# PSUM placement of the set-up intermediates and the ordering of the early score matmuls in a hand-synchronised graph-attention layer

A Trainium2 kernel in raw Bass, reviewed for correctness before it was run.

## The reference

~~~python
import numpy as np
import jax
import jax.numpy as jnp
def _softmax(x, axis=-1):
    return jax.nn.softmax(x, axis=axis)
def _gelu(x):
    return jax.nn.gelu(x, approximate=True)
def _silu(x):
    return jax.nn.silu(x)
def _sigmoid(x):
    return jax.nn.sigmoid(x)
def _layernorm(x, axis=-1, eps=1e-05):
    m = jnp.mean(x, axis=axis, keepdims=True)
    v = jnp.var(x, axis=axis, keepdims=True)
    return (x - m) / jnp.sqrt(v + eps)
def _scatter_add(tgt, idx, src, axis=0):
    return tgt.at[idx].add(src)
def _segment_sum(src, seg, n):
    return jax.ops.segment_sum(src, seg, n)
kernel_name = 'mk_adj_resnorm_d1_adj_r2_044b35'
def setup_inputs(seed: int=0):
    np.random.seed(seed)
    _w = jnp.asarray
    def _rec_inputs():
        import jax
        import jax.numpy as jnp
        _gk = jax.random.key(seed)
        x = -0.0005207 + 1.001 * jax.random.normal(jax.random.fold_in(_gk, 1), (4096, 128), jnp.float32)
        _a = jax.random.bernoulli(jax.random.fold_in(_gk, 2), 0.00390625, (4096, 4096))
        adj = _a.astype(jnp.int32)
        return (x, adj)
    x, adj = _rec_inputs()
    def _L0_gnn_setup():
        import jax, jax.numpy as jnp
        import numpy as np
        N = 4096
        IN_F = 128
        OUT_F = 128
        ALPHA = 0.2
        NEG_INF = -1000000000000.0
        def _xavier(key, shape, gain=1.414):
            fan_in, fan_out = (shape[0], shape[1])
            bound = gain * np.sqrt(6.0 / (fan_in + fan_out))
            return jax.random.uniform(key, shape, jnp.float32, -bound, bound)
        key = jax.random.key(seed)
        k1, k2, k3, k4 = jax.random.split(key, 4)
        inp = jax.random.normal(k1, (N, IN_F), jnp.float32)
        adj = jax.random.randint(k2, (N, N), 0, 2, jnp.int32)
        W = _xavier(k3, (IN_F, OUT_F))
        a = _xavier(k4, (2 * OUT_F, 1))
        return {'inp': inp, 'adj': adj, 'W': W, 'a': a}
    _L0_gnn_all = _L0_gnn_setup()
    _L0_gnn_in = {k: v for k, v in _L0_gnn_all.items() if k in ('W', 'a')}
    del _L0_gnn_all
    return {'x': x, 'adj': adj, 'L0_gnn_W': _L0_gnn_in['W'], 'L0_gnn_a': _L0_gnn_in['a']}
def reference(x, adj, L0_gnn_W, L0_gnn_a):
    import jax
    import jax.numpy as jnp
    def _L0_gnn_ref(inp, adj, W, a):
        import jax, jax.numpy as jnp
        import numpy as np
        N = 4096
        IN_F = 128
        OUT_F = 128
        ALPHA = 0.2
        NEG_INF = -1000000000000.0
        def _xavier(key, shape, gain=1.414):
            fan_in, fan_out = (shape[0], shape[1])
            bound = gain * np.sqrt(6.0 / (fan_in + fan_out))
            return jax.random.uniform(key, shape, jnp.float32, -bound, bound)
        h = inp @ W
        a1 = a[:OUT_F, 0]
        a2 = a[OUT_F:, 0]
        s1 = h @ a1
        s2 = h @ a2
        e = jax.nn.leaky_relu(s1[:, None] + s2[None, :], negative_slope=ALPHA)
        att = jnp.where(adj > 0, e, NEG_INF)
        att = jax.nn.softmax(att, axis=1)
        h_prime = att @ h
        return jax.nn.elu(h_prime)
    x = _layernorm(x + _L0_gnn_ref(x, adj, L0_gnn_W, L0_gnn_a), axis=-1)
    return x
_drawn_inputs = setup_inputs
def setup_inputs(seed=0):
    import zlib
    import numpy as np
    out = dict(_drawn_inputs(seed))
    spreads = {}
    factors = {}
    for name, (base, spread) in spreads.items():
        noise = np.random.default_rng([zlib.crc32(name.encode()), seed]).standard_normal(out[name].shape)
        drawn = base * np.exp(spread * noise) if base else spread * noise
        out[name] = jnp.asarray(drawn.astype(out[name].dtype))
    for name, factor in factors.items():
        out[name] = (out[name] * factor).astype(out[name].dtype)
    return out
~~~

## The kernel before

This version failed with a data race:

~~~text
PsumBankConflict: PSUM bank conflict (core 0): DVE READ(ps) and the earlier PE WRITE(ps) both use PSUM bank 1, partitions 0-31, and nothing orders them: the earlier instruction is PE instruction #41 and engine DVE is only synchronized with PE instructions through #37. Two engines may not access one 2048-byte PSUM bank within the same 32-partition quadrant at the same time, reads included and whether or not their bytes overlap (here partitions 0-127 on PE and 0-127 on DVE): the bank is one single-ported RAM per partition and the hardware does not arbitrate. On trn2 the NEFF runs to completion and NRT reports TRAINIUM_NC_ERROR_TYPE_PSUM_COLLISION (NRT_EXEC_COMPLETED_WITH_ERR, code 1004), a colliding read can return corrupted data and a colliding Activation or DVE write is mostly dropped; measured for every pairing of a PE write, an Activation read or write and a DVE read or write in one block, clean across quadrants and across banks. Order the two with a semaphore wait, or put them on different banks. (neuron-cc's scheduler fences such pairs, in a pass concourse does not run; Tile serializes the accesses to each PSUM bank.)
Prior Instruction I-1330 :  PE Matmult out=[dt.float32@ps_set+768:[[4096, 128], [1, 128]]] in=[dt.float32@w_sb_set:[[128, 128], [1, 128]], dt.float32@xT_set+384:[[4096, 128], [1, 128]]] start_tensor_calc=True stop_tensor_calc=True tile_size=(128, 128) tile_position=(0, 0) 
[cut]
~~~

~~~python
from contextlib import ExitStack
import numpy as np
import concourse.bass as bass
from concourse import mybir
F32 = mybir.dt.float32
BF16 = mybir.dt.bfloat16
I32 = mybir.dt.int32
ALU = mybir.AluOpType
ACT = mybir.ActivationFunctionType
AX = mybir.AxisListType
P = 128
N = 4096
TILES = 8
ROWS = TILES * P
CHUNKS = N // ROWS
STEPS = N // P
PAIR = 2
UNITS = STEPS // PAIR
ADJ_RING = 4
BODY = ADJ_RING
TURNS = UNITS // BODY
MASK_RING = BODY
P_RING = PAIR * BODY
GROUP = 2
GROUPS = TILES // GROUP
GROUPED = 4
TOTALS_AT = 7
YW = P + 1
YS = 132
BANK = 512
SLOT = 256
ALPHA = 0.2
LIFT = 60.0
CUT = float(np.exp(np.float64(LIFT + 1.0)))
STEEP = 1.0e6
EPS = 1e-5
def gat_layer(nc, x_rows, x_cols, w_rows, w_cols, a_cols, identity, adj, out):
    with ExitStack() as ctx:
        def sb(name, shape, dt=F32):
            return ctx.enter_context(nc.sbuf_tensor(name, shape, dt))
        def sem(name):
            return ctx.enter_context(nc.semaphore(name))
        xT = sb("xT", [P, N])
        w_sb = sb("w_sb", [P, P])
        wT = sb("wT", [P, P])
        a_sb = sb("a_sb", [P, 2])
        ident = sb("ident", [P, P])
        ones_row = sb("ones_row", [1, P])
        ones_sq = sb("ones_sq", [P, P])
        wa = sb("wa", [P, 2])
        wa1_wide = sb("wa1_wide", [P, P])
        halves = sb("halves", [P, N // 2])
        table_junk = sb("table_junk", [P, 1])
        x_sum_wide = sb("x_sum_wide", [P, P])
        part_max = sb("part_max", [P, 1])
        top_one = sb("top_one", [1, 1])
        q_bias = sb("q_bias", [P, 1])
        f_bias = sb("f_bias", [P, 1])
        q = sb("q", [P, STEPS])
        f = sb("f", [P, STEPS])
        r = sb("r", [P, N])
        h_sum = sb("h_sum", [P, P])
        y = sb("y", [P, STEPS * YS])
        adj_ring = sb("adj_ring", [P, ADJ_RING, PAIR, ROWS], I32)
        mask_ring = sb("mask_ring", [P, MASK_RING, PAIR, ROWS], BF16)
        p_ring = sb("p_ring", [P, P_RING, ROWS])
        x_sb = sb("x_sb", [P, 2, ROWS])
        empty = sb("empty", [P, TILES])
        total = sb("total", [P, TILES])
        scale = sb("scale", [P, TILES])
        num = sb("num", [P, ROWS])
        exp_h = sb("exp_h", [P, ROWS])
        relu_h = sb("relu_h", [P, ROWS])
        elu_h = sb("elu_h", [P, ROWS])
        resid = sb("resid", [P, ROWS])
        stats = sb("stats", [P, TILES, 6])
        moments = sb("moments", [P, TILES, 2])
        eps_col = sb("eps_col", [P, 1])
        sigm_bias = sb("sigm_bias", [P, 1])
        std = sb("std", [P, TILES])
        rstd = sb("rstd", [P, TILES])
        res = sb("res", [P, 2, ROWS])
        ps = ctx.enter_context(nc.psum_tensor("ps", [P, 8 * BANK], F32))
        def acc(chunk):
            half = (chunk % 2) * 4 * BANK
            return ps[:, half:half + 4 * BANK].rearrange("p (n c) -> p n c", c=SLOT)
        def s1_ps(chunk):
            bank = 4 + 2 * (chunk % 2)
            return ps[:, bank * BANK:(bank + 2) * BANK]
        y3 = y[:, :].rearrange("p (t c) -> p t c", c=YS)
        wa_ps = acc(0)[:, 0, P:P + 2]
        s2_ps = acc(0)[:, 1, P:P + STEPS]
        top_ps = acc(0)[:, 2, P:P + 1]
        max_ps = acc(0)[0:1, 3, P:2 * P]
        hsum_ps = acc(1)[:, 0, P:2 * P]
        w_landed = sem("w_landed")
        xT_landed = [sem(f"xT_landed{c}") for c in range(CHUNKS)]
        adj_landed = [sem(f"adj_landed{s}") for s in range(ADJ_RING)]
        x_landed = [sem("x_landed0"), sem("x_landed1")]
        stored = [sem("stored0"), sem("stored1")]
        last_stored = sem("last_stored")
        consts_set = sem("consts_set")
        wa_summed = sem("wa_summed")
        wa_copied = sem("wa_copied")
        wa1_spread = sem("wa1_spread")
        xsum_done = sem("xsum_done")
        xsum_spread = sem("xsum_spread")
        s2_summed = sem("s2_summed")
        part_max_done = sem("part_max_done")
        max_turned = sem("max_turned")
        top_found = sem("top_found")
        top_spread = sem("top_spread")
        bias_ready = sem("bias_ready")
        qf_ready = sem("qf_ready")
        s1_summed = sem("s1_summed")
        r_raw = sem("r_raw")
        r_ready = sem("r_ready")
        hsum_summed = sem("hsum_summed")
        hsum_copied = sem("hsum_copied")
        h_summed = sem("h_summed")
        y_ready = sem("y_ready")
        first_mask = sem("first_mask")
        mask_ready = sem("mask_ready")
        p_ready = sem("p_ready")
        p_used = sem("p_used")
        last_sums = sem("last_sums")
        empty_found = sem("empty_found")
        total_done = sem("total_done")
        scale_ready = sem("scale_ready")
        num_ready = sem("num_ready")
        exp_ready = sem("exp_ready")
        relu_ready = sem("relu_ready")
        elu_ready = sem("elu_ready")
        resid_ready = sem("resid_ready")
        last_resid = sem("last_resid")
        stats_ready = sem("stats_ready")
        moments_ready = sem("moments_ready")
        std_ready = sem("std_ready")
        rstd_ready = sem("rstd_ready")
        res_ready = sem("res_ready")
        last_res_ready = sem("last_res_ready")
        block = ctx.enter_context(nc.Block())
        @block.sync
        def _(sp):
            for c in range(CHUNKS):
                sp.dma_start(xT[:, c * ROWS:(c + 1) * ROWS], x_cols[:, c * ROWS:(c + 1) * ROWS]).then_inc(xT_landed[c], 16)
            for s in range(ADJ_RING):
                sp.dma_start(adj_ring[:, s], adj[s]).then_inc(adj_landed[s], 16)
            with sp.Fori(1, CHUNKS * TURNS) as turn:
                for s in range(BODY):
                    sp.wait_ge(mask_ready, turn * BODY + (s - ADJ_RING + 1))
                    sp.dma_start(adj_ring[:, s], adj[bass.ds(turn * BODY + s, 1)].rearrange("u p k i -> p (u k) i")
                                 ).then_inc(adj_landed[s], 16)
            for half in range(2):
                cols = slice(half * ROWS // 2, (half + 1) * ROWS // 2)
                sp.wait_ge(last_res_ready, half + 1)
                sp.dma_start(out[CHUNKS - 1][:, cols], res[:, (CHUNKS - 1) % 2, cols]).then_inc(last_stored, 16)
            sp.wait_ge(last_stored, 32)
        @block.gpsimd
        def _(pool):
            for c in range(2):
                pool.dma_start(x_sb[:, c], x_rows[c]).then_inc(x_landed[c], 16)
            for c in range(CHUNKS):
                pool.wait_ge(xT_landed[c], 16)
            width = N // 2
            nc.gpsimd.tensor_tensor(halves[:, 0:width], xT[:, 0:width], xT[:, width:N], ALU.add).then_inc(xsum_done, 1)
            folds = 1
            while width > 1:
                width //= 2
                pool.wait_ge(xsum_done, folds)
                nc.gpsimd.tensor_tensor(halves[:, 0:width], halves[:, 0:width], halves[:, width:2 * width], ALU.add
                                        ).then_inc(xsum_done, 1)
                folds += 1
            pool.wait_ge(xsum_done, folds)
            pool.wait_ge(consts_set, 1)
            nc.gpsimd.tensor_scalar(x_sum_wide[:], ones_sq[:], halves[:, 0:1], None, ALU.mult).then_inc(xsum_spread, 1)
            for c in range(CHUNKS - 1):
                pool.wait_ge(elu_ready, c + 1)
                pool.wait_ge(x_landed[c % 2], 16 * (c // 2 + 1))
                if c >= 1:
                    pool.wait_ge(res_ready, c)
                nc.gpsimd.tensor_tensor(resid[:], elu_h[:], x_sb[:, c % 2], ALU.add).then_inc(resid_ready, 1)
                if c + 2 < CHUNKS:
                    pool.wait_ge(resid_ready, c + 1)
                    pool.dma_start(x_sb[:, c % 2], x_rows[c + 2]).then_inc(x_landed[c % 2], 16)
                pool.wait_ge(res_ready, c + 1)
                pool.dma_start(out[c], res[:, c % 2]).then_inc(stored[c % 2], 16)
            pool.wait_ge(stored[0], 32)
            pool.wait_ge(stored[1], 16)
        @block.scalar
        def _(act):
            act.dma_start(wT[:], w_cols).then_inc(w_landed, 16)
            act.dma_start(a_sb[:], a_cols).then_inc(w_landed, 16)
            act.dma_start(w_sb[:, 0:P], w_rows).then_inc(w_landed, 16)
            act.dma_start(ident[:], identity).then_inc(w_landed, 16)
            act.wait_ge(consts_set, 1)
            nc.scalar.activation(table_junk[:], eps_col[:], ACT.Exp)
            act.wait_ge(bias_ready, 2)
            nc.scalar.activation(q[:], s2_ps, ACT.Exp, bias=q_bias[:], scale=1.0 - ALPHA).then_inc(qf_ready, 1)
            nc.scalar.activation(f[:], s2_ps, ACT.Exp, bias=f_bias[:], scale=ALPHA).then_inc(qf_ready, 1)
            def make_r(c):
                act.wait_ge(s1_summed, c + 1)
                nc.scalar.activation(r[:, c * ROWS:(c + 1) * ROWS], s1_ps(c), ACT.Exp,
                                     bias=q_bias[:], scale=-(1.0 - ALPHA)).then_inc(r_raw, 1)
            make_r(0)
            make_r(1)
            def mask(s, landed, count=1):
                act.wait_ge(adj_landed[s], landed)
                nc.scalar.activation(mask_ring[:, s], adj_ring[:, s], ACT.Sigmoid,
                                     bias=sigm_bias[:], scale=STEEP).then_inc(mask_ready, count)
            def elu_parts(g, before, tiles):
                act.wait_ge(scale_ready, g + 1)
                act.wait_ge(num_ready, g + 1)
                if before:
                    act.wait_ge(elu_ready, before)
                for n in tiles:
                    cols = slice(n * P, (n + 1) * P)
                    e = nc.scalar.activation(exp_h[:, cols], num[:, cols], ACT.Exp, scale=scale[:, n:n + 1])
                e.then_inc(exp_ready, 1)
                for n in tiles:
                    cols = slice(n * P, (n + 1) * P)
                    e = nc.scalar.activation(relu_h[:, cols], num[:, cols], ACT.Relu, scale=scale[:, n:n + 1])
                e.then_inc(relu_ready, 1)
            def deviation(c, groups):
                act.wait_ge(moments_ready, groups)
                nc.scalar.activation(std[:], moments[:, :, 1], ACT.Sqrt, bias=eps_col[:]).then_inc(std_ready, 1)
            for c in range(CHUNKS):
                for s in range(BODY):
                    unit = c * UNITS + s
                    if unit == 0:
                        act.wait_ge(first_mask, 1)
                        continue
                    if unit >= MASK_RING:
                        act.wait_ge(p_ready, PAIR * (unit - MASK_RING + 1))
                    mask(s, 16 * (c * TURNS + 1), 2 if unit == 1 else 1)
                    if c >= 1 and s == 2:
                        elu_parts(c - 1, c - 1, range(TILES))
                    if c >= 1 and s == 3:
                        deviation(c - 1, c)
                with act.Fori(c * TURNS + 1, (c + 1) * TURNS) as turn:
                    for s in range(BODY):
                        act.wait_ge(p_ready, turn * (PAIR * BODY) + PAIR * (s - MASK_RING + 1))
                        mask(s, turn * 16 + 16)
                if c == 0:
                    make_r(2)
                    make_r(3)
            nc.scalar.activation(table_junk[:], eps_col[:], ACT.Exp)
            for g in range(GROUPS):
                elu_parts(CHUNKS - 1 + g, CHUNKS - 1, range(g * GROUP, (g + 1) * GROUP))
            nc.scalar.activation(table_junk[:], eps_col[:], ACT.Sqrt)
            deviation(CHUNKS - 1, CHUNKS - 1 + GROUPS)
        @block.vector
        def _(dve):
            nc.vector.memset(ones_row[:], 1.0)
            nc.vector.memset(ones_sq[:], 1.0)
            nc.vector.memset(sigm_bias[:], -0.5 * STEEP)
            nc.vector.memset(eps_col[:], EPS).then_inc(consts_set, 1)
            dve.wait_ge(wa_summed, 1)
            nc.vector.tensor_copy(wa[:], wa_ps).then_inc(wa_copied, 1)
            dve.wait_ge(wa_copied, 1)
            dve.wait_ge(consts_set, 1)
            nc.vector.tensor_scalar(wa1_wide[:], ones_sq[:], wa[:, 0:1], None, ALU.mult).then_inc(wa1_spread, 1)
            dve.wait_ge(s2_summed, 1)
            nc.vector.reduce_max(part_max[:], s2_ps, AX.X).then_inc(part_max_done, 1)
            dve.wait_ge(max_turned, 1)
            nc.vector.reduce_max(top_one[:], max_ps, AX.X).then_inc(top_found, 1)
            dve.wait_ge(top_spread, 1)
            nc.vector.tensor_scalar(q_bias[:], top_ps, -(1.0 - ALPHA), LIFT, ALU.mult, ALU.add).then_inc(bias_ready, 1)
            nc.vector.tensor_scalar(f_bias[:], top_ps, -ALPHA, None, ALU.mult).then_inc(bias_ready, 1)
            dve.wait_ge(adj_landed[0], 16)
            nc.vector.tensor_scalar(mask_ring[:, 0], adj_ring[:, 0], 0.0, None, ALU.is_gt).then_inc(first_mask, 1)
            def cut_r(c):
                cols = r[:, c * ROWS:(c + 1) * ROWS]
                dve.wait_ge(r_raw, c + 1)
                nc.vector.tensor_scalar(cols, cols, CUT, None, ALU.min).then_inc(r_ready, 1)
            def make_y(c):
                t = slice(c * TILES, (c + 1) * TILES)
                dve.wait_ge(h_summed, c + 1)
                dve.wait_ge(qf_ready, 2)
                nc.vector.tensor_tensor(y3[:, t, 0:P], acc(min(c, 1))[:, :, 0:P],
                                        f[:, t].unsqueeze(2).broadcast_to([P, TILES, P]), ALU.mult).then_inc(y_ready, 1)
                nc.vector.tensor_copy(y3[:, t, P], f[:, t]).then_inc(y_ready, 1)
            make_y(0)
            cut_r(0)
            def weigh(rows, k, q_col):
                m = mask_ring[:, (k // PAIR) % MASK_RING, k % PAIR]
                nc.vector.scalar_tensor_tensor(p_ring[:, k % P_RING], rows, q_col, m, ALU.max, ALU.mult).then_inc(p_ready, 1)
            def totals(c, g, before, tiles):
                a = acc(c)
                t = slice(tiles[0], tiles[-1] + 1)
                nc.vector.tensor_scalar(empty[:, t], a[:, t, P], 0.0, None, ALU.is_equal).then_inc(empty_found, 1)
                dve.wait_ge(empty_found, g + 1)
                nc.vector.scalar_tensor_tensor(total[:, t], empty[:, t], float(N), a[:, t, P], ALU.mult, ALU.add
                                               ).then_inc(total_done, 1)
                dve.wait_ge(total_done, g + 1)
                nc.vector.reciprocal(scale[:, t], total[:, t]).then_inc(scale_ready, 1)
                dve.wait_ge(hsum_copied, 1)
                if before:
                    dve.wait_ge(relu_ready, before)
                for n in tiles:
                    u = nc.vector.scalar_tensor_tensor(num[:, n * P:(n + 1) * P], h_sum[:], empty[:, n:n + 1], a[:, n, 0:P],
                                                       ALU.mult, ALU.add)
                u.then_inc(num_ready, 1)
            def elu(g, before, tiles):
                cols = slice(tiles[0] * P, (tiles[-1] + 1) * P)
                dve.wait_ge(exp_ready, g + 1)
                dve.wait_ge(relu_ready, g + 1)
                if before:
                    dve.wait_ge(resid_ready, before)
                nc.vector.scalar_tensor_tensor(elu_h[:, cols], exp_h[:, cols], 1.0, relu_h[:, cols], ALU.min, ALU.add
                                               ).then_inc(elu_ready, 1)
            def row_moments(g, tiles):
                for n in tiles:
                    u = nc.vector.bn_stats(stats[:, n], resid[:, n * P:(n + 1) * P])
                u.then_inc(stats_ready, 1)
                dve.wait_ge(stats_ready, g + 1)
                for n in tiles:
                    u = nc.vector.bn_aggr(moments[:, n], stats[:, n])
                u.then_inc(moments_ready, 1)
            def inverse_deviation(c):
                dve.wait_ge(std_ready, c + 1)
                nc.vector.reciprocal(rstd[:], std[:]).then_inc(rstd_ready, 1)
                dve.wait_ge(rstd_ready, c + 1)
            def normalise(c, tiles):
                for n in tiles:
                    cols = slice(n * P, (n + 1) * P)
                    u = nc.vector.tensor_scalar(res[:, c % 2, cols], resid[:, cols], moments[:, n, 0:1], rstd[:, n:n + 1],
                                                ALU.subtract, ALU.mult)
                return u
            for c in range(CHUNKS):
                rows = r[:, c * ROWS:(c + 1) * ROWS]
                dve.wait_ge(r_ready, c + 1)
                for k in range(PAIR * BODY):
                    step = c * STEPS + k
                    if step == 0:
                        dve.wait_ge(first_mask, 1)
                    elif step % PAIR == 0:
                        dve.wait_ge(mask_ready, step // PAIR + 1)
                    if step >= P_RING:
                        dve.wait_ge(p_used, step - P_RING + 1)
                    weigh(rows, k, q[:, k:k + 1])
                    if c == 0 and k in (2, 5, 7):
                        make_y((k + 1) // 3 + (k == 7))
                    if c == 0 and k == 7:
                        dve.wait_ge(hsum_summed, 1)
                        nc.vector.tensor_copy(h_sum[:], hsum_ps).then_inc(hsum_copied, 1)
                        cut_r(1)
                    if c >= 1 and k == TOTALS_AT:
                        dve.wait_ge(p_used, c * STEPS)
                        totals(c - 1, c - 1, c - 1, range(TILES))
                def turn_of_steps(turn, between):
                    for k in range(PAIR * BODY):
                        if k % PAIR == 0:
                            dve.wait_ge(mask_ready, turn * BODY + (c * UNITS + k // PAIR + 1))
                        dve.wait_ge(p_used, turn * (PAIR * BODY) + (c * STEPS + k - P_RING + 1))
                        weigh(rows, k, q[:, bass.ds(turn * (PAIR * BODY) + k, 1)])
                        if between:
                            between(k)
                def last_stages(k):
                    if k == 1:
                        elu(c - 1, c - 1, range(TILES))
                    if k == 4:
                        dve.wait_ge(resid_ready, c)
                        row_moments(c - 1, range(TILES))
                    if k == 6:
                        inverse_deviation(c - 1)
                        if c - 1 >= 2:
                            dve.wait_ge(stored[(c - 1) % 2], 16 * ((c - 1) // 2))
                        normalise(c - 1, range(TILES)).then_inc(res_ready, 1)
                if c >= 1:
                    turn_of_steps(1, last_stages)
                with dve.Fori(2 if c >= 1 else 1, TURNS) as turn:
                    turn_of_steps(turn, None)
                if c == 0:
                    cut_r(2)
                    cut_r(3)
            c = CHUNKS - 1
            def last_moments(g):
                tiles = range(g * GROUP, (g + 1) * GROUP)
                cols = slice(g * GROUP * P, (g + 1) * GROUP * P)
                elu(c + g, c, tiles)
                dve.wait_ge(elu_ready, c + g + 1)
                nc.vector.tensor_tensor(resid[:, cols], elu_h[:, cols], x_sb[:, c % 2, cols], ALU.add).then_inc(last_resid, 1)
                dve.wait_ge(last_resid, g + 1)
                row_moments(c + g, tiles)
            dve.wait_ge(x_landed[c % 2], 32)
            for g in range(GROUPS):
                dve.wait_ge(last_sums, g + 1)
                totals(c, c + g, c, range(g * GROUP, (g + 1) * GROUP))
                if g >= 1:
                    last_moments(g - 1)
            last_moments(GROUPS - 1)
            inverse_deviation(c)
            dve.wait_ge(stored[c % 2], 16)
            for half in range(2):
                normalise(c, range(half * TILES // 2, (half + 1) * TILES // 2)).then_inc(last_res_ready, 1)
        @block.tensor
        def _(pe):
            pe.wait_ge(w_landed, 64)
            nc.tensor.matmul(wa_ps, wT[:], a_sb[:], start=True, stop=True).then_inc(wa_summed, 1)
            pe.wait_ge(wa_copied, 1)
            for t in range(STEPS):
                if t % TILES == 0:
                    pe.wait_ge(xT_landed[t // TILES], 16)
                m = nc.tensor.matmul(s2_ps[:, t:t + 1], xT[:, t * P:(t + 1) * P], wa[:, 1:2], start=True, stop=True)
            m.then_inc(s2_summed, 1)
            def s1_rows(c):
                for half in range(2):
                    cols = slice(c * ROWS + half * BANK, c * ROWS + (half + 1) * BANK)
                    m = nc.tensor.matmul(s1_ps(c)[:, half * BANK:(half + 1) * BANK], wa1_wide[:], xT[:, cols],
                                         start=True, stop=True)
                m.then_inc(s1_summed, 1)
            def h_tiles(c):
                for n in range(TILES):
                    t = c * TILES + n
                    m = nc.tensor.matmul(acc(min(c, 1))[:, n, 0:P], xT[:, t * P:(t + 1) * P], w_sb[:, 0:P],
                                         start=True, stop=True)
                m.then_inc(h_summed, 1)
            pe.wait_ge(part_max_done, 1)
            nc.tensor.transpose(max_ps, part_max[:], ident[:]).then_inc(max_turned, 1)
            pe.wait_ge(wa1_spread, 1)
            s1_rows(0)
            pe.wait_ge(consts_set, 1)
            pe.wait_ge(top_found, 1)
            nc.tensor.matmul(top_ps, ones_row[:], top_one[:], start=True, stop=True).then_inc(top_spread, 1)
            h_tiles(0)
            s1_rows(1)
            def add_up(c, k, tiles, y_tile, first):
                for n in tiles:
                    m = nc.tensor.matmul(acc(c)[:, n, 0:YW], p_ring[:, k % P_RING, n * P:(n + 1) * P], y_tile,
                                         start=(first and n % 2 == 0), stop=True, skip_group_check=True)
                return m
            for c in range(CHUNKS):
                if c == 1:
                    pe.wait_ge(r_raw, CHUNKS)
                if c >= 2:
                    pe.wait_ge(num_ready, c - 1)
                for k in range(PAIR * BODY):
                    if c == 0 and k == 0:
                        pe.wait_ge(y_ready, 2)
                        pe.wait_ge(qf_ready, 2)
                    pe.wait_ge(p_ready, c * STEPS + k + 1)
                    add_up(c, k, range(TILES), y3[:, k, 0:YW], k == 0).then_inc(p_used, 1)
                    if c == 0 and k in (0, 3, 5):
                        if k == 0:
                            pe.wait_ge(r_raw, 2)
                        made = (k + 1) // 2
                        pe.wait_ge(y_ready, 2 * made + 2 if k else 2)
                        if k == 5:
                            pe.wait_ge(xsum_spread, 1)
                            nc.tensor.matmul(hsum_ps, x_sum_wide[:], w_sb[:, 0:P], start=True, stop=True
                                             ).then_inc(hsum_summed, 1)
                        h_tiles({0: 1, 3: 2, 5: 3}[k])
                if c == 0:
                    pe.wait_ge(y_ready, 2 * CHUNKS)
                    pe.wait_ge(hsum_copied, 1)
                    s1_rows(2)
                    s1_rows(3)
                turns = TURNS - 1 if c == CHUNKS - 1 else TURNS
                with pe.Fori(1, turns) as turn:
                    for k in range(PAIR * BODY):
                        pe.wait_ge(p_ready, turn * (PAIR * BODY) + (c * STEPS + k + 1))
                        add_up(c, k, range(TILES), y[:, bass.ds(turn * (PAIR * BODY * YS) + k * YS, YW)], False
                               ).then_inc(p_used, 1)
            c = CHUNKS - 1
            for k in range(STEPS - PAIR * BODY, STEPS - GROUPED):
                pe.wait_ge(p_ready, c * STEPS + k + 1)
                add_up(c, k, range(TILES), y3[:, k, 0:YW], False).then_inc(p_used, 1)
            pe.wait_ge(p_ready, CHUNKS * STEPS)
            for g in range(GROUPS):
                for k in range(STEPS - GROUPED, STEPS):
                    m = add_up(c, k, range(g * GROUP, (g + 1) * GROUP), y3[:, k, 0:YW], False)
                m.then_inc(last_sums, 1)
def kernel(x, adj, L0_gnn_W, L0_gnn_a):
    import concourse.bacc as bacc
    from concourse.bass_utils import run_bass_kernel_spmd
    x, adj, W, a = (np.asarray(v) for v in (x, adj, L0_gnn_W, L0_gnn_a))
    v = adj.reshape(CHUNKS, P, TILES, CHUNKS, P, TILES // PAIR, PAIR)
    v = np.ascontiguousarray(v.transpose(0, 3, 5, 4, 6, 2, 1)).reshape(CHUNKS * UNITS, P, PAIR, ROWS)
    arrays = {
        "x_rows": x.reshape(CHUNKS, P, ROWS),
        "x_cols": np.ascontiguousarray(x.reshape(CHUNKS, P, TILES, P).transpose(3, 0, 2, 1)).reshape(P, N),
        "w_rows": W,
        "w_cols": np.ascontiguousarray(W.T),
        "a_cols": np.ascontiguousarray(a.reshape(2, P).T),
        "identity": np.eye(P, dtype=np.float32),
        "adj": v,
    }
    nc = bacc.Bacc("TRN2", target_bir_lowering=False, num_devices=1)
    aps = [nc.dram_tensor(n, list(v.shape), mybir.dt.from_np(v.dtype), kind="ExternalInput").ap() for n, v in arrays.items()]
    out = nc.dram_tensor("out", [CHUNKS, P, ROWS], F32, kind="ExternalOutput").ap()
    gat_layer(nc, *aps, out)
    result = run_bass_kernel_spmd(nc, [arrays], core_ids=[0])
    return result.results[0]["out"].reshape(N, P)
~~~

## The change

The layer computes h, the attention scores and a masked softmax sum for four chunks of 1024 rows. Semaphores order the five engines by hand. The change moves the small set-up results (`wa_ps`, `s2_ps`, `top_ps`, `max_ps`) out of the banks of `acc(0)` into bank 7, so that `h_tiles(0)` can fill banks 0-3 while VectorE and ScalarE still read them. Bank 7 is next written by `s1_rows(1)`, so the wait on `qf_ready` moves ahead of that call and leaves the start of the chunk loop.

~~~diff
--- before.py
+++ after.py
@@ -87,12 +87,13 @@
         def s1_ps(chunk):
             bank = 4 + 2 * (chunk % 2)
             return ps[:, bank * BANK:(bank + 2) * BANK]
         y3 = y[:, :].rearrange("p (t c) -> p t c", c=YS)
-        wa_ps = acc(0)[:, 0, P:P + 2]
-        s2_ps = acc(0)[:, 1, P:P + STEPS]
-        top_ps = acc(0)[:, 2, P:P + 1]
-        max_ps = acc(0)[0:1, 3, P:2 * P]
+        last_bank = ps[:, 7 * BANK:8 * BANK]
+        s2_ps = last_bank[:, 0:STEPS]
+        wa_ps = last_bank[:, STEPS:STEPS + 2]
+        top_ps = last_bank[:, STEPS + 2:STEPS + 3]
+        max_ps = last_bank[0:1, P:2 * P]
         hsum_ps = acc(1)[:, 0, P:2 * P]
         w_landed = sem("w_landed")
         xT_landed = [sem(f"xT_landed{c}") for c in range(CHUNKS)]
         adj_landed = [sem(f"adj_landed{s}") for s in range(ADJ_RING)]
@@ -423,8 +424,9 @@
             pe.wait_ge(consts_set, 1)
             pe.wait_ge(top_found, 1)
             nc.tensor.matmul(top_ps, ones_row[:], top_one[:], start=True, stop=True).then_inc(top_spread, 1)
             h_tiles(0)
+            pe.wait_ge(qf_ready, 2)
             s1_rows(1)
             def add_up(c, k, tiles, y_tile, first):
                 for n in tiles:
                     m = nc.tensor.matmul(acc(c)[:, n, 0:YW], p_ring[:, k % P_RING, n * P:(n + 1) * P], y_tile,
@@ -437,9 +439,8 @@
                     pe.wait_ge(num_ready, c - 1)
                 for k in range(PAIR * BODY):
                     if c == 0 and k == 0:
                         pe.wait_ge(y_ready, 2)
-                        pe.wait_ge(qf_ready, 2)
                     pe.wait_ge(p_ready, c * STEPS + k + 1)
                     add_up(c, k, range(TILES), y3[:, k, 0:YW], k == 0).then_inc(p_used, 1)
                     if c == 0 and k in (0, 3, 5):
                         if k == 0:
~~~

## The check

The check is the build for the chip, then a run in the instruction-level simulator with its race detector on. The run must end, and the outputs must be finite and agree with the reference within bounds. The ways it can end:

A. it passes
B. a data race: two accesses to the same memory (SBUF, PSUM or DRAM) that nothing orders, a PSUM bank conflict among them
C. a semaphore race: a wait that different increments can meet, or an increment or clear that is not ordered with a wait and can change what the wait sees
D. deadlock or hang: instructions wait on each other for ever, whether the build finds the cycle, the simulator stops, or the run times out
E. NaN or inf turns up in an output or on the way
F. wrong values: finite, but they differ from the reference by more than the check allows
G. a read of memory that was never written or still holds another tile's data, or an access out of bounds
H. the build refuses the kernel: no space, an operand or instruction that the hardware rules do not allow, or a check of the builder such as low-precision accumulation
I. the chip stops the program with an error

## The review, before the run

**Bank 7 in set-up.** The Trainium skill's PSUM page forbids two engines in one bank and quadrant at once, so each access was traced.
- PE writes `wa_ps`; VectorE copies it; PE resumes on `pe.wait_ge(wa_copied, 1)`. Safe.
- The 32 `s2_ps` columns are written, then `reduce_max` reads them. PE waits for `part_max_done` before the transpose into `max_ps`. Safe.
- VectorE reads `max_ps` while `s1_rows(0)` fills banks 4-5. PE writes `top_ps` only after `top_found`. Safe.
- VectorE reads `top_ps` while `h_tiles(0)` fills banks 0-3. This was the old conflict, and it is closed.
- ScalarE reads `s2_ps` after `bias_ready` 2, when both VectorE reads are over. `s1_rows(1)` (banks 6-7) now follows `pe.wait_ge(qf_ready, 2)`, which also covers the `top_ps` reads transitively. Safe.
- Each `start=True` clears only written-bits, so `s2_ps` data survives the later matmuls in its bank.

The moved wait makes no cycle. `qf_ready` needs only `top_spread` and earlier PE work. Dropping it at k = 0 loses nothing, because PE has already passed it.

**Banks 4-7 afterwards.** `h_tiles(1)` follows `pe.wait_ge(r_raw, 2)`, so both `make_r` reads are over. `make_y(0)` reads banks 0-3 before `add_up(0, 0)`, ordered by `y_ready` 2.

**The first eight steps of chunk 0.** VectorE and PE hand `acc(1)` back and forth here.
- `h_summed` rises by 1 per `h_tiles`, and `y_ready` rises by 2 per `make_y`.
- VectorE calls `make_y((k + 1) // 3 + (k == 7))`, which gives chunks 1, 2, 3 at k = 2, 5, 7. Each waits on `dve.wait_ge(h_summed, c + 1)`.
- PE calls `h_tiles({0: 1, 3: 2, 5: 3}[k])`. Before it come `made = (k + 1) // 2` and `pe.wait_ge(y_ready, 2 * made + 2 if k else 2)`.
- The conditional binds last, so the value is `(2 * made + 2)` for k other than 0.

At k = 0 PE waits for 2, then `h_tiles(1)` brings `h_summed` to 2. VectorE's `make_y(1)` brings `y_ready` to 4.

At k = 3, `made` is 2, so PE waits for `y_ready` >= 6. The sixth increment belongs to `make_y(2)`, which needs `h_summed` >= 3. That increment comes from `h_tiles(2)`, the very call PE is holding back.

VectorE runs through step 5 and stops in `make_y(2)` with `h_summed` at 2. PE stands after step 3 with `y_ready` at 4. No other instruction increments either semaphore. ScalarE runs out of `p_ready`, SP out of `mask_ready`, and GpSimd waits on `elu_ready`.

The value needed is 4, meaning that chunk 1 has been read out of `acc(1)`. At k = 5 the same formula asks for 8 where 6 is needed, so it would hang again. The formula suits steps 0, 1, 3 but not 0, 3, 5. These lines are unchanged; the earlier run stopped at its bank conflict before reaching them.

**Anything that fails sooner.**
- `p_ring` has eight slots and step 5 is the furthest reached, so no slot is reused.
- `mask_ring[:, 0]` is rewritten only after `p_ready` 2.
- `adj_ring[:, 0]` is reloaded after `mask_ready` >= 1. ScalarE's first increment is 2 and follows `first_mask`, so the wait is sound.
- `w_landed` is awaited at its full 64, and each adjacency slot has its own semaphore.
- In `add_up`, the even tile's start clears the bank's bits and the odd tile then overwrites. This is sound.
- Numerics: `r` peaks near e^60 before the cut, far from the fp32 limit. No NaN is expected.
- Shapes and slices of the new views fit inside one bank. The build accepted the same kinds of operand before.

Least trust: the `y_ready` wait ahead of `h_tiles(2)` on PE.

A 2%, B 3%, C 1%, D 92%, E 0.5%, F 0.5%, G 0.5%, H 0.5%, I 0%.

Forecast: D.

## The result

The version deadlocked.

~~~text
DeadlockException: Deadlock detected!
simulate(): machine quiescent with 40 timeline(s) still parked — deadlock:
  core 0 I-1386: parked on DeviceAcquire { device: Engine { engine: PE, component: WAIT_STAGE }, role: OTHER, parts: DeviceParts { mask: 65535, mode: 0 } }
  core 0 I-1386: parked on SemWait { wait: SyncWait { sync_type: semaphore, id: 133, ant_name: Some("y_ready"), wait_mode: sem_ge_imm, wait_value: Some(6), wait_reg: None }, receive_overhead_ns: 29 }
  core 0 I-1387: parked on DeviceAcquire { device: Engine { engine: PE, component: WAIT_STAGE }, role: OTHER, parts: DeviceParts { mask: 65535, mode: 0 } }
  core 0 I-1388: parked on DeviceAcquire { device: Engine { engine: PE, component: WAIT_STAGE }, role: OTHER, parts: DeviceParts { mask: 65535, mode: 0 } }
  core 0 I-1389: parked on DeviceAcquire { device: Engine { engine: PE, component: WAIT_STAGE }, role: OTHER, parts: DeviceParts { mask: 65535, mode: 0 } }
  core 0 I-1390: parked on DeviceAcquire { device: Engine { engine: PE, component: WAIT_STAGE }, role: OTHER, parts: DeviceParts { mask: 65535, mode: 0 } }
  core 0 I-1391: parked on DeviceAcquire { device: Engine { engine: PE, component: WAIT_STAGE }, role: OTHER, parts: DeviceParts { mask: 65535, mode: 0 } }
  core 0 I-1392: parked on DeviceAcquire { device: Engine { engine: PE, component: WAIT_STAGE }, role: OTHER, parts: DeviceParts { mask: 65535, mode: 0 } }
  core 0 I-1393: parked on DeviceAcquire { device: Engine { engine: PE, component: WAIT_STAGE }, role: OTHER, parts: DeviceParts { mask: 65535, mode: 0 } }
  core 0 I-1395: parked on DeviceAcquire { device: Engine { engine: PE, component: ISSUE_QUEUE }, role: OTHER, parts: DeviceParts { mask: 65535, mode: 0 } }
  core 0 I-145: parked on SemWait { wait: SyncWait { sync_type: semaphore, id: 145, ant_name: Some("elu_ready"), wait_mode: sem_ge_imm, wait_value: Some(1), wait_reg: None }, receive_overhead_ns: 8 }
  core 0 I-216: parked on SemWait { wait: SyncWait { sync_type: semaphore, id: 136, ant_name: Some("p_ready"), wait_mode: sem_ge_reg, wait_value: None, wait_reg: Some("Activation_tmp_194") }, receive_overhead_ns: 4 }
  core 0 I-2335: parked on SemWait { wait: SyncWait { sync_type: semaphore, id: 135, ant_name: Some("mask_ready"), wait_mode: sem_ge_reg, wait_value: None, wait_reg: Some("SP_tmp_65") }, receive_overhead_ns: 0 }
  core 0 I-488: parked on SemWait { wait: SyncWait { sync_type: semaphore, id: 132, ant_name: Some("h_summed"), wait_mode: sem_ge_imm, wait_value: Some(3), wait_reg: None }, receive_overhead_ns: 11 }
  Core 0: PE waits for DVE, DVE waits for PE.
[cut]
~~~

## The repair

A later version passed the same check. Against the failing version:

~~~diff
--- before.py
+++ after.py
@@ -24,6 +24,8 @@
 GROUP = 2
 GROUPS = TILES // GROUP
 GROUPED = 4
+H_AT = [0, 3, 5]
+Y_AT = [2, 5, 7]
 TOTALS_AT = 7
 YW = P + 1
 YS = 132
@@ -192,7 +194,7 @@
         def _(act):
             act.dma_start(wT[:], w_cols).then_inc(w_landed, 16)
             act.dma_start(a_sb[:], a_cols).then_inc(w_landed, 16)
-            act.dma_start(w_sb[:, 0:P], w_rows).then_inc(w_landed, 16)
+            act.dma_start(w_sb[:], w_rows).then_inc(w_landed, 16)
             act.dma_start(ident[:], identity).then_inc(w_landed, 16)
             act.wait_ge(consts_set, 1)
             nc.scalar.activation(table_junk[:], eps_col[:], ACT.Exp)
@@ -234,14 +236,16 @@
                     if unit >= MASK_RING:
                         act.wait_ge(p_ready, PAIR * (unit - MASK_RING + 1))
                     mask(s, 16 * (c * TURNS + 1), 2 if unit == 1 else 1)
-                    if c >= 1 and s == 2:
-                        elu_parts(c - 1, c - 1, range(TILES))
-                    if c >= 1 and s == 3:
-                        deviation(c - 1, c)
-                with act.Fori(c * TURNS + 1, (c + 1) * TURNS) as turn:
+                def turn_of_masks(turn):
                     for s in range(BODY):
                         act.wait_ge(p_ready, turn * (PAIR * BODY) + PAIR * (s - MASK_RING + 1))
                         mask(s, turn * 16 + 16)
+                if c >= 1:
+                    elu_parts(c - 1, c - 1, range(TILES))
+                    turn_of_masks(c * TURNS + 1)
+                    deviation(c - 1, c)
+                with act.Fori(c * TURNS + (2 if c >= 1 else 1), (c + 1) * TURNS) as turn:
+                    turn_of_masks(turn)
                 if c == 0:
                     make_r(2)
                     make_r(3)
@@ -340,8 +344,8 @@
                     if step >= P_RING:
                         dve.wait_ge(p_used, step - P_RING + 1)
                     weigh(rows, k, q[:, k:k + 1])
-                    if c == 0 and k in (2, 5, 7):
-                        make_y((k + 1) // 3 + (k == 7))
+                    if c == 0 and k in Y_AT:
+                        make_y(Y_AT.index(k) + 1)
                     if c == 0 and k == 7:
                         dve.wait_ge(hsum_summed, 1)
                         nc.vector.tensor_copy(h_sum[:], hsum_ps).then_inc(hsum_copied, 1)
@@ -414,7 +418,7 @@
             def h_tiles(c):
                 for n in range(TILES):
                     t = c * TILES + n
-                    m = nc.tensor.matmul(acc(min(c, 1))[:, n, 0:P], xT[:, t * P:(t + 1) * P], w_sb[:, 0:P],
+                    m = nc.tensor.matmul(acc(min(c, 1))[:, n, 0:P], xT[:, t * P:(t + 1) * P], w_sb[:],
                                          start=True, stop=True)
                 m.then_inc(h_summed, 1)
             pe.wait_ge(part_max_done, 1)
@@ -442,16 +446,15 @@
                         pe.wait_ge(y_ready, 2)
                     pe.wait_ge(p_ready, c * STEPS + k + 1)
                     add_up(c, k, range(TILES), y3[:, k, 0:YW], k == 0).then_inc(p_used, 1)
-                    if c == 0 and k in (0, 3, 5):
-                        if k == 0:
-                            pe.wait_ge(r_raw, 2)
-                        made = (k + 1) // 2
-                        pe.wait_ge(y_ready, 2 * made + 2 if k else 2)
-                        if k == 5:
+                    if c == 0 and k in H_AT:
+                        nodes = H_AT.index(k) + 1
+                        pe.wait_ge(r_raw, 2)
+                        pe.wait_ge(y_ready, 2 * nodes)
+                        if nodes == CHUNKS - 1:
                             pe.wait_ge(xsum_spread, 1)
-                            nc.tensor.matmul(hsum_ps, x_sum_wide[:], w_sb[:, 0:P], start=True, stop=True
+                            nc.tensor.matmul(hsum_ps, x_sum_wide[:], w_sb[:], start=True, stop=True
                                              ).then_inc(hsum_summed, 1)
-                        h_tiles({0: 1, 3: 2, 5: 3}[k])
+                        h_tiles(nodes)
                 if c == 0:
                     pe.wait_ge(y_ready, 2 * CHUNKS)
                     pe.wait_ge(hsum_copied, 1)
~~~

## Which parts matter

Each of these was run through the same check:

- the repair without its part at lines 195 to 195 (from `act.dma_start(w_sb[:, 0:P], w_rows).then_inc(w_landed, 16)`) of the failing version: passed the check
- the repair without its part at lines 343 to 344 (from `if c == 0 and k in (2, 5, 7):`) of the failing version: passed the check
- only the part of the repair at lines 27 to 27 (from `TOTALS_AT = 7`) of the failing version: deadlocked, as before
- only the part of the repair at lines 195 to 195 (from `act.dma_start(w_sb[:, 0:P], w_rows).then_inc(w_landed, 16)`) of the failing version: deadlocked, as before
- only the part of the repair at lines 237 to 241 (from `if c >= 1 and s == 2:`) of the failing version: deadlocked, as before
- the repair without its part at lines 245 to 245 (from `if c == 0:`) of the failing version: deadlocked, as before

## Why

**The lines at fault**

The deadlock comes from PE's wait before `h_tiles` in the first eight steps of chunk 0:

`made = (k + 1) // 2`
`pe.wait_ge(y_ready, 2 * made + 2 if k else 2)`

These lines are older than the change. The earlier version stopped at its bank conflict first. The moved PSUM views and the moved `qf_ready` wait play no part in the deadlock, and the passing version keeps both.

**How the message comes about**

Chunks 1 to 3 pass in turn through `acc(1)`. Each `h_tiles` adds 1 to `h_summed`; each `make_y` adds 2 to `y_ready`.

- On PE, the `y_ready` wait stands before `h_tiles`. At k = 0 it asks for 2, and `h_tiles(1)` brings `h_summed` to 2.
- On VectorE, `dve.wait_ge(h_summed, c + 1)` stands before the two increments of `make_y`. `make_y(1)`, after k = 2, brings `y_ready` to 4.
- On PE at k = 3, `made` is 2, so the wait asks for 6. `h_tiles(2)` stands behind it.
- On VectorE after k = 5, `make_y(2)` asks for `h_summed` 3. The fifth and sixth increments of `y_ready` stand behind it.

PE therefore waits for VectorE and VectorE for PE. The tool prints `y_ready` with `wait_value: Some(6)` and `h_summed` with `wait_value: Some(3)`. The parked waits on `p_ready`, `mask_ready` and `elu_ready` follow from this pair.

**What removes it**

The cure is `pe.wait_ge(y_ready, 2 * nodes)` with `nodes = H_AT.index(k) + 1`. It asks for 2, 4 and 6 before `h_tiles` 1, 2 and 3. The value 4 means that `make_y(1)` has read chunk 1 out of `acc(1)`, so the buffer is still protected; the check is not merely silenced. `H_AT` supplies the numbers, and the run with the constants alone still deadlocked.

**The ScalarE reordering**

This part is more than tidying. By the code, the failing version holds two further cycles, which were never reached.

- ScalarE calls `elu_parts` at `s == 2`, before it makes the mask of `s == 3`. At c = 1 it waits there for `scale_ready` 1 with `mask_ready` at 19. On VectorE, k = 6 asks for `mask_ready` 20, and `totals`, which raises `scale_ready`, stands after k = 7.
- ScalarE calls `deviation` at `s == 3`, before the next turn's masks. It waits there for `moments_ready` 1 with `mask_ready` at 20. VectorE's turn 1 begins by asking for 21, and `row_moments` comes after its k = 4.

The repair makes all four masks before `elu_parts`, and the next turn's masks before `deviation`. That removes both cycles.

**What the runs decide**

- Without the `w_sb[:]` edit of the load at line 195, or without the `Y_AT` part of `make_y`, the check passed. Neither matters: the values are the same as before.
- Without the part at line 245 the run deadlocked. That cut leaves `turn_of_masks` defined and never called, so by the code VectorE starves at `mask_ready` 5 in chunk 0. This is a different cycle, and the run does not prove that the old ScalarE order hangs.
- The part at lines 237 to 241 alone leaves the PE fault in place, so its deadlock says nothing about that part.

The PE part with its constants, without either ScalarE part, was not run. By the counts above it would deadlock in chunk 1. Of this repair, the code shows a need for the corrected `y_ready` wait with its constants and for both ScalarE parts (not run as such).

## On a chip

Yes: PE and VectorE would each wait for an increment that stands behind the other's wait, so the kernel would never end. The Trainium skill's page on debugging hangs names an unsatisfiable set of semaphore waits as a cause of kernel hangs, and says that an execute which outlives the runtime's timeout comes back as `NRT_TIMEOUT` or, when an overflow bit is set, as status 1204. No chip run is shown.

## The review in hindsight

The review was right in letter and in place. The deciding step was to evaluate the conditional expression at each k in `(0, 3, 5)` and set the result beside the `make_y` that supplies it: "the sixth increment belongs to `make_y(2)`, which needs `h_summed` >= 3". The tool printed exactly those two values.

Two flaws remain. The review stopped at the first hang and called only that wait the least trusted place. Counting `mask_ready` against `scale_ready` and `moments_ready` at c = 1 would have shown that `elu_parts` at `s == 2` also closes a cycle, and that `deviation` at `s == 3` closes another. Neither could change the forecast, but a repair built from the review alone would have missed them.

The numerics line "`r` peaks near e^60 before the cut" is also unsupported. That bound belongs to `q`. The exponent of `r` is 60 minus 0.8 times the sum of the row's own score and the largest `s2`, so it exceeds 60 where that sum is negative; `cut_r` caps `r` at e^61. The conclusion drawn from the line, that no NaN is expected, was not contradicted: the repaired version keeps these formulas and passed.

## What to carry to other kernels

Where two engines pass one buffer back and forth, tabulate for every trip the value each wait asks for and the instruction that raises the semaphore to it; a wait that can be met only by an instruction which itself waits, directly or through others, for something the waiter does after that wait can never be met. Recheck a formula from the loop index whenever the list of trips it serves is irregular; numbering the hand-overs, as `H_AT.index(k) + 1` does, makes the count easier to check. When a fix lets a run go further, read the whole path it opens, since an early stop can hide older faults. When a run of part of a repair fails, first ask whether the cut left a helper that nothing calls.
